# A change to a kernel

A Trainium2 kernel in raw Bass. Each change is traced through the code before it is run; then its result is given, and at the end why.

## The inputs

The reference program's inputs, by name, type and shape:

~~~text
x: float32 [2, 256, 512]
ctx_4096: float32 [2, 512, 512]
g_xattn: float32 [1]
g_ffn: float32 [1]
L0_xattn_x1_scale: float32 [1]
L0_xattn_x1_zp: float32 [1]
L0_xattn_x2_scale: float32 [1]
L0_xattn_x2_zp: float32 [1]
L0_ffn_w_gate: float32 [1376, 512]
L0_ffn_w_up: float32 [1376, 512]
L0_ffn_w_down: float32 [512, 1376]
~~~

## The kernel

This version passes the check below.

~~~python
from contextlib import ExitStack
import concourse.bass as bass
from concourse import mybir
F32 = mybir.dt.float32
BF16 = mybir.dt.bfloat16
F16 = mybir.dt.float16
I16 = mybir.dt.int16
ALU = mybir.AluOpType
ACT = mybir.ActivationFunctionType
AX_X = mybir.AxisListType.X
P = 128
F16_ZERO = 1536.0
ROUND = 1.5 * 2.0**23 + 0x6600
QMID = 128.0
LEVELS = 127.0
LN_EPS = 1e-5
CLIP = 1e-5
def gated_layer(nc, x, ctx, w_gate_t, w_up_t, w_down_t, params, out):
    B, S, H = x.shape
    K = ctx.shape[1]
    I = w_gate_t.shape[1]
    T = B * S // P
    TB = S // P
    C = H // P
    KC = K // P
    NB = -(-I // P)
    LAST = I - (NB - 1) * P
    IP = NB * P
    G = 3
    GW = -(-I // G)
    R = 5
    LOT = 4
    group = [(j * GW, min(I, (j + 1) * GW)) for j in range(G)]
    W_COUNT = float(I * H)
    assert K == H and H == 512 and LAST % 32 == 0 and TB == 2
    TURNS = [(0, 0), (0, 1), (0, 2), (1, 0), (1, 1), (0, 3), (1, 2), (1, 3)]
    WARM = [31, 16, 10, 6]
    out_part = [(t, 0, H) for t in range(T - 1)] + [(T - 1, 0, H // 2), (T - 1, H // 2, H)]
    down_part = [(0, 4), (4, 8), (8, NB)]
    with ExitStack() as stack:
        def sb(name, shape, dt):
            return stack.enter_context(nc.sbuf_tensor(name, shape, dt))
        def psum(name, shape, dt):
            return stack.enter_context(nc.psum_tensor(name, shape, dt))
        def sem(name):
            return stack.enter_context(nc.semaphore(name))
        prm = sb("prm", [P, 6], F32)
        gates = sb("gates", [P, 2], F32)
        inv_s = sb("inv_s", [P, 2], F32)
        mid_z = sb("mid_z", [P, 2], F32)
        neg_d = sb("neg_d", [P, 2], F32)
        c_attn = sb("c_attn", [P, 2], F32)
        c_mid = sb("c_mid", [P, 2], F32)
        c_kdd = sb("c_kdd", [P, 1], F32)
        tok_rest = sb("tok_rest", [P, T], F32)
        xs = sb("xs", [P, T, H], F32)
        xq32 = sb("xq32", [P, T, H], F32)
        xq16 = sb("xq16", [P, T, H], BF16)
        ctx32 = sb("ctx32", [P, B, KC, H], F32)
        ctxq = sb("ctxq", [P, B, KC, H], BF16)
        p1t = sb("p1t", [P, C, T * P], BF16)
        x2t = sb("x2t", [P, C, T * P], BF16)
        wg32 = sb("wg32", [P, C, I], F32)
        wu32 = sb("wu32", [P, C, I], F32)
        wd32 = sb("wd32", [P, NB, H], F32)
        wgq = sb("wgq", [P, C, I], BF16)
        wuq = sb("wuq", [P, C, I], BF16)
        wdq = sb("wdq", [P, NB, H], BF16)
        gated = sb("gated", [P, T, IP], F32)
        prod_t = sb("prod_t", [P, 2, NB, P], BF16)
        junk_c = sb("junk_c", [P, 1], F32)
        eps_c = sb("eps_c", [P, 1], F32)
        round_c = sb("round_c", [P, 1], F32)
        id_bf = sb("id_bf", [P, P], BF16)
        id_f16 = sb("id_f16", [P, P], F16)
        ones_bf = sb("ones_bf", [P, P], BF16)
        ones_32 = sb("ones_32", [P, P], F32)
        zeros = sb("zeros", [P, 512], BF16)
        stats = sb("stats", [P, 2, T, 6], F32)
        mv = sb("mv", [P, 2, T, 2], F32)
        ln = sb("ln", [P, 2, 8, T], F32)
        amax = sb("amax", [P, T], F32)
        isx = sb("isx", [P, T], F32)
        gated_f = sb("gated_f", [P, T], F32)
        gq = sb("gq", [P, 4, T], F32)
        c_out = sb("c_out", [P, T], F32)
        part = sb("part", [P, 3, C], F32)
        wmean = sb("wmean", [P, 3], F32)
        winv = sb("winv", [P, 3], F32)
        w_gu = sb("w_gu", [P, 1], F32)
        k_down = sb("k_down", [P, 1], F32)
        ring = [psum(f"ring{i}", [P, 512], F32) for i in range(R)]
        bank_t = [psum(f"bank_t{i}", [P, 1024], F16) for i in range(2)]
        bank_o = psum("bank_o", [P, 512], F32)
        col_bank = [bank_o, ring[T]]
        row_bank = ring[T - 1]
        def turned(t, dt):
            return bank_t[t % 2][:].bitcast(dt)[:, 0:C * P]
        prm_in = sem("prm_in")
        x_in = [sem(f"x_in{t}") for t in range(T)]
        ctx_in = [sem(f"ctx_in{i}") for i in range(2 * B)]
        w_in = [[sem(f"w{n}_in{i}") for i in range(C if n < 2 else len(down_part))] for n in range(3)]
        out_done = sem("out_done")
        consts_ready = sem("consts_ready")
        zeros_ready = sem("zeros_ready")
        pool_step = sem("pool_step")
        tanh_ready = sem("tanh_ready")
        prm_ready = sem("prm_ready")
        dve_step = sem("dve_step")
        var_ready = sem("var_ready")
        root_ready = sem("root_ready")
        norm1_ready = sem("norm1_ready")
        x_rounded = sem("x_rounded")
        x_rounded_act = sem("x_rounded_act")
        ctx_rounded_act = sem("ctx_rounded_act")
        ctx_rounded_pool = sem("ctx_rounded_pool")
        ctxq_ready = sem("ctxq_ready")
        xq_ready = sem("xq_ready")
        turned_ready = sem("turned_ready")
        p1t_ready = sem("p1t_ready")
        col_sums = sem("col_sums")
        row_sums = sem("row_sums")
        tok_rest_ready = sem("tok_rest_ready")
        rest_ready = sem("rest_ready")
        x_rest_dve = sem("x_rest_dve")
        x_rest_pool = sem("x_rest_pool")
        attn_ready = sem("attn_ready")
        x1_ready = sem("x1_ready")
        centred = sem("centred")
        x2_rounded = sem("x2_rounded")
        turned2_ready = sem("turned2_ready")
        x2t_ready = sem("x2t_ready")
        part_ready = sem("part_ready")
        total_ready = sem("total_ready")
        winv_ready = sem("winv_ready")
        w_rounded = [sem(f"w{n}_rounded") for n in range(2)]
        w_rounded_pool = [sem(f"w{n}_rounded_pool") for n in range(3)]
        w_rounded_act = sem("w_rounded_act")
        wq_ready = [sem(f"w{n}q_ready") for n in range(3)]
        gate_ready = sem("gate_ready")
        relu_ready = sem("relu_ready")
        square_ready = sem("square_ready")
        square_pool = sem("square_pool")
        up_ready = sem("up_ready")
        prod_ready = sem("prod_ready")
        pscale_ready = sem("pscale_ready")
        prod_rounded = sem("prod_rounded")
        prod_rounded_dve = sem("prod_rounded_dve")
        prod_turned = sem("prod_turned")
        prod_t_ready = [sem(f"prod_t_ready{h}") for h in range(2)]
        down_ready = sem("down_ready")
        out_ready = sem("out_ready")
        x_dram = x.rearrange("b (t p) h -> p (b t) h", p=P)
        out_dram = out.rearrange("b (t p) h -> p (b t) h", p=P)
        ctx_dram = ctx.rearrange("b (c p) n -> b p c n", p=P)
        gu_dram = [w.rearrange("(c p) i -> c p i", p=P) for w in (w_gate_t, w_up_t)]
        gu_32, gu_q = (wg32, wu32), (wgq, wuq)
        w_q16 = [w[:].bitcast(I16) for w in (wgq, wuq, wdq)]
        def piece(view, n, j):
            if n < 2:
                return view[:, :, group[j][0]:group[j][1]]
            return view[:, down_part[j][0]:down_part[j][1], :]
        def half_ctx(i):
            return i // 2, slice((i % 2) * KC // 2, (i % 2 + 1) * KC // 2)
        def blocks_of_lot(h):
            return (0, LOT) if h == 0 else (LOT, NB)
        round_on = [["dve", "pool", "act"], ["dve", "pool", "dve"], ["pool", "pool", "pool"]]
        sum_on = [["act"] * 4, ["act"] * 4, ["act"] * 3]
        def rounded_before(n, j):
            return round_on[n][:j + 1].count(round_on[n][j])
        def round_weights(eng, n, j):
            return eng.tensor_scalar(piece(w_q16[n], n, j), piece((wg32, wu32, wd32)[n], n, j),
                                     winv[:, n:n + 1], 0.0, ALU.mult, ALU.add)
        def summed(n, i):
            if n < 2:
                return gu_32[n][:, i, :], gu_q[n][:, i, :]
            lo, hi = down_part[i]
            return wd32[:, lo:hi, :], wdq[:, lo:hi, :]
        def weights_landed(eng, n, i):
            eng.wait_ge(w_in[n][i], 32 if (n, i) == (2, len(down_part) - 1) else 16)
        def turn_of(n, t, j):
            return TURNS.index((n, t)) * G + j
        def turn_of_down(t):
            return 2 * T * G + t - 1
        down_bank = [bank_o] + [ring[turn_of_down(t) % R] for t in range(1, T)]
        block = stack.enter_context(nc.Block())
        @block.sync
        def _(sp):
            for t in range(T):
                sp.dma_start(xs[:, t, :], x_dram[:, t, :]).then_inc(x_in[t], 16)
            for i in range(2 * B):
                b, rows = half_ctx(i)
                sp.dma_start(ctx32[:, b, rows, :], ctx_dram[b][:, rows, :]).then_inc(ctx_in[i], 16)
            for n in range(2):
                for c in range(C):
                    sp.dma_start(gu_32[n][:, c, :], gu_dram[n][c]).then_inc(w_in[n][c], 16)
            full = w_down_t[0:(NB - 1) * P].rearrange("(n p) h -> p n h", p=P)
            for i, (lo, hi) in enumerate(down_part):
                end = min(hi, NB - 1)
                sp.dma_start(wd32[:, lo:end, :], full[:, lo:end, :]).then_inc(w_in[2][i], 16)
            sp.dma_start(wd32[0:LAST, NB - 1, :], w_down_t[(NB - 1) * P:I, :]).then_inc(w_in[2][-1], 16)
            for i, (t, lo, hi) in enumerate(out_part):
                sp.wait_ge(out_ready, i + 1)
                sp.dma_start(out_dram[:, t, lo:hi], xs[:, t, lo:hi]).then_inc(out_done, 16)
            sp.wait_ge(out_done, 16 * len(out_part))
        @block.gpsimd
        def _(pool):
            g = nc.gpsimd
            g.memset(eps_c[:], LN_EPS)
            g.memset(round_c[:], ROUND)
            g.memset(part[:], 0.0)
            g.memset(ones_bf[:], 1.0)
            g.memset(id_bf[:], 0.0)
            g.memset(id_f16[:], 0.0)
            g.memset(ones_32[:], 1.0).then_inc(pool_step, 1)
            pool.wait_ge(pool_step, 1)
            for eye in (id_bf, id_f16):
                last = g.affine_select(out=eye[:], in_=eye[:], compare_op=ALU.not_equal, fill=1.0, base=0,
                                       pattern=[[-1, P]], channel_multiplier=1)
            last.then_inc(pool_step, 1)
            pool.wait_ge(pool_step, 2)
            g.memset(wd32[LAST:P, NB - 1, :], 0.0).then_inc(pool_step, 1)
            pool.wait_ge(pool_step, 3)
            for t in range(T):
                last = g.memset(gated[:, t, I:IP], ROUND)
            last.then_inc(consts_ready, 1)
            pool.wait_ge(prm_ready, 1)
            for i in (1, 3):
                b, rows = half_ctx(i)
                pool.wait_ge(ctx_in[i], 16)
                g.tensor_scalar(ctxq[:, b, rows, :].bitcast(I16), ctx32[:, b, rows, :], inv_s[:, 1:2],
                                neg_d[:, 1:2], ALU.mult, ALU.add).then_inc(ctx_rounded_pool, 1)
            for t in range(TB, T):
                pool.wait_ge(rest_ready, t + 1)
                g.tensor_tensor(xs[:, t, :], xs[:, t, :], xq32[:, t, :], ALU.add).then_inc(x_rest_pool, 1)
            for n in range(3):
                pool.wait_ge(winv_ready, n + 1)
                for j in range(len(round_on[n])):
                    if round_on[n][j] == "pool":
                        round_weights(g, n, j).then_inc(w_rounded_pool[n], 1)
            pool.wait_ge(relu_ready, T * G)
            g.tensor_tensor(gated[:, T - 1, 0:I], gated[:, T - 1, 0:I], gated[:, T - 1, 0:I],
                            ALU.mult).then_inc(square_pool, 1)
        @block.scalar
        def _(act):
            s = nc.scalar
            act.dma_start(prm[:], params.partition_broadcast(P)).then_inc(prm_in, 16)
            act.wait_ge(prm_in, 16)
            s.activation(gates[:], prm[:, 0:2], ACT.Tanh).then_inc(tanh_ready, 1)
            act.wait_ge(consts_ready, 1)
            s.activation(junk_c[:], eps_c[:], ACT.Sqrt)
            def sum_weights(n, i):
                weights_landed(act, n, i)
                src, dst = summed(n, i)
                s.activation(dst, src, ACT.Abs, accum_out=part[:, n, i:i + 1]).then_inc(part_ready, 1)
            def round_ctx(i):
                b, rows = half_ctx(i)
                act.wait_ge(ctx_in[i], 16)
                s.activation(ctxq[:, b, rows, :].bitcast(I16), ctx32[:, b, rows, :], ACT.Identity,
                             bias=neg_d[:, 1:2], scale=inv_s[:, 1:2]).then_inc(ctx_rounded_act, 1)
            def zero_point_rest(t):
                act.wait_ge(col_sums, t // TB + 1)
                act.wait_ge(tok_rest_ready, t // TB + 1)
                s.activation(xq32[:, t, :], col_bank[t // TB][:], ACT.Identity, bias=tok_rest[:, t:t + 1],
                             scale=c_mid[:, 0:1]).then_inc(rest_ready, 1)
            def centre(b):
                act.wait_ge(var_ready, b + 2)
                sl = slice(b * TB, (b + 1) * TB)
                s.activation(ln[:, 1, 1, sl], ln[:, 1, 0, sl], ACT.Sqrt).then_inc(root_ready, 1)
                for t in range(b * TB, (b + 1) * TB):
                    s.activation(xq32[:, t, :], xs[:, t, :], ACT.Identity,
                                 bias=ln[:, 1, 2, t:t + 1]).then_inc(centred, 1)
            def gate_relu(t):
                for j, (lo, hi) in enumerate(group):
                    act.wait_ge(gate_ready, t * G + j + 1)
                    s.activation(gated[:, t, lo:hi], ring[turn_of(0, t, j) % R][:, 0:hi - lo],
                                 ACT.Relu).then_inc(relu_ready, 1)
            def gate_square(t):
                act.wait_ge(relu_ready, (t + 1) * G)
                s.activation(gated[:, t, 0:I], gated[:, t, 0:I], ACT.Square).then_inc(square_ready, 1)
            def round_gate(j):
                act.wait_ge(winv_ready, 1)
                s.activation(piece(w_q16[0], 0, j), piece(wg32, 0, j), ACT.Copy,
                             scale=winv[:, 0:1]).then_inc(w_rounded_act, 1)
            def round_product(t):
                act.wait_ge(pscale_ready, t + 1)
                s.activation(gated[:, t, 0:I], gated[:, t, 0:I], ACT.Identity,
                             bias=round_c[:], scale=gq[:, 2, t:t + 1]).then_inc(prod_rounded, 1)
            def keep_product(t, h):
                act.wait_ge(prod_turned, 2 * t + h + 1)
                if h == 0 and t >= 2:
                    act.wait_ge(down_ready, t - 1)
                lo, hi = blocks_of_lot(h)
                s.activation(prod_t[:, t % 2, lo:hi, :],
                             bank_t[h][:, 0:(hi - lo) * P].rearrange("p (n q) -> p n q", q=P),
                             ACT.Copy, bias=-F16_ZERO).then_inc(prod_t_ready[h], 1)
            act.wait_ge(var_ready, 1)
            s.activation(ln[:, 0, 1, :], ln[:, 0, 0, :], ACT.Sqrt).then_inc(root_ready, 1)
            act.wait_ge(prm_ready, 1)
            round_ctx(0)
            act.wait_ge(norm1_ready, 1)
            for t in range(TB, T):
                s.activation(xq16[:, t, :].bitcast(I16), xs[:, t, :], ACT.Identity,
                             bias=ln[:, 0, 6, t:t + 1], scale=ln[:, 0, 5, t:t + 1]).then_inc(x_rounded_act, 1)
            round_ctx(2)
            zero_point_rest(0)
            zero_point_rest(1)
            sum_weights(0, 0)
            zero_point_rest(2)
            zero_point_rest(3)
            sum_weights(0, 1)
            centre(0)
            sum_weights(0, 2)
            sum_weights(0, 3)
            sum_weights(1, 0)
            sum_weights(1, 1)
            round_gate(2)
            centre(1)
            sum_weights(1, 2)
            sum_weights(1, 3)
            gate_relu(0)
            sum_weights(2, 0)
            gate_square(0)
            gate_relu(1)
            gate_relu(2)
            sum_weights(2, 1)
            sum_weights(2, 2)
            gate_square(1)
            gate_square(2)
            gate_relu(3)
            for t in range(T - 1):
                round_product(t)
                keep_product(t, 0)
                keep_product(t, 1)
            keep_product(T - 1, 0)
        @block.vector
        def _(dve):
            v = nc.vector
            steps = [0]
            def mark(ins):
                steps[0] += 1
                ins.then_inc(dve_step, 1)
                return steps[0]
            def link(ins):
                dve.wait_ge(dve_step, mark(ins))
            def stats_of(m, t):
                return mark(v.bn_stats(stats[:, m, t, :], xs[:, t, :]))
            v.memset(zeros[:], 0.0).then_inc(zeros_ready, 1)
            for t in range(TB):
                dve.wait_ge(x_in[t], 16)
                stats_of(0, t)
            dve.wait_ge(prm_in, 16)
            v.reciprocal(inv_s[:], prm[:, 2:4])
            v.tensor_scalar(neg_d[:], prm[:, 4:6], -QMID, None, ALU.add)
            mids = mark(v.tensor_scalar(mid_z[:], prm[:, 4:6], -1.0, QMID, ALU.mult, ALU.add))
            s1s2 = mark(v.tensor_scalar(c_attn[:, 0:1], prm[:, 2:3], prm[:, 3:4], None, ALU.mult))
            dve.wait_ge(dve_step, mids)
            v.tensor_scalar(c_kdd[:], mid_z[:, 0:1], mid_z[:, 1:2], float(K), ALU.mult,
                            ALU.mult).then_inc(prm_ready, 1)
            dve.wait_ge(tanh_ready, 1)
            dve.wait_ge(dve_step, s1s2)
            c_done = mark(v.tensor_tensor(c_attn[:, 1:2], c_attn[:, 0:1], gates[:, 0:1], ALU.mult))
            for t in range(TB, T):
                dve.wait_ge(x_in[t], 16)
                last = stats_of(0, t)
            dve.wait_ge(dve_step, c_done)
            v.tensor_scalar(c_mid[:], mid_z[:], c_attn[:, 1:2], None, ALU.mult)
            v.tensor_tensor(c_kdd[:], c_kdd[:], c_attn[:, 1:2], ALU.mult)
            dve.wait_ge(dve_step, last)
            for t in range(T):
                last = v.bn_aggr(mv[:, 0, t, :], stats[:, 0, t, :])
            link(last)
            def newton(m, sl, between=()):
                w = ln[:, m, :, sl]
                between = list(between)
                def step(ins):
                    n = mark(ins)
                    if between:
                        between.pop(0)()
                    dve.wait_ge(dve_step, n)
                step(v.reciprocal(w[:, 1], w[:, 1]))
                step(v.tensor_tensor(w[:, 3], w[:, 0], w[:, 1], ALU.mult))
                step(v.tensor_tensor(w[:, 3], w[:, 3], w[:, 1], ALU.mult))
                step(v.tensor_scalar(w[:, 3], w[:, 3], -0.5, 1.5, ALU.mult, ALU.add))
                step(v.tensor_tensor(w[:, 3], w[:, 3], w[:, 1], ALU.mult))
            every = slice(0, T)
            v.tensor_scalar(ln[:, 0, 0, :], mv[:, 0, :, 1], LN_EPS, None, ALU.add).then_inc(var_ready, 1)
            dve.wait_ge(root_ready, 1)
            newton(0, every)
            link(v.tensor_scalar(ln[:, 0, 5, :], ln[:, 0, 3, :], inv_s[:, 0:1], None, ALU.mult))
            link(v.tensor_tensor(ln[:, 0, 4, :], ln[:, 0, 5, :], mv[:, 0, :, 0], ALU.mult))
            v.tensor_scalar(ln[:, 0, 6, :], ln[:, 0, 4, :], -1.0, neg_d[:, 0:1], ALU.mult,
                            ALU.add).then_inc(norm1_ready, 1)
            dve.wait_ge(norm1_ready, 1)
            def round_x(t):
                v.tensor_scalar(xq16[:, t, :].bitcast(I16), xs[:, t, :], ln[:, 0, 5, t:t + 1],
                                ln[:, 0, 6, t:t + 1], ALU.mult, ALU.add).then_inc(x_rounded, 1)
            def clip_x(t):
                if t < TB:
                    dve.wait_ge(x_rounded, t + 1)
                else:
                    dve.wait_ge(x_rounded_act, t - TB + 1)
                v.tensor_scalar(xq16[:, t, :], xq16[:, t, :].bitcast(I16), -QMID, QMID - 1.0, ALU.max,
                                ALU.min).then_inc(xq_ready, 1)
            def clip_ctx(i):
                b, rows = half_ctx(i)
                dve.wait_ge((ctx_rounded_act, ctx_rounded_pool)[i % 2], i // 2 + 1)
                v.tensor_scalar(ctxq[:, b, rows, :], ctxq[:, b, rows, :].bitcast(I16), -QMID, QMID - 1.0,
                                ALU.max, ALU.min).then_inc(ctxq_ready, 1)
            def keep_p1t(t):
                dve.wait_ge(turned_ready, t + 1)
                v.tensor_copy(p1t[:, :, t * P:(t + 1) * P],
                              turned(t, BF16).rearrange("p (c q) -> p c q", q=P)).then_inc(p1t_ready, 1)
            def token_rest(b):
                dve.wait_ge(row_sums, b + 1)
                sl = slice(b * TB, (b + 1) * TB)
                v.tensor_scalar(tok_rest[:, sl], row_bank[:, sl], c_mid[:, 1:2], c_kdd[:], ALU.mult,
                                ALU.add).then_inc(tok_rest_ready, 1)
            def add_rest(t):
                dve.wait_ge(rest_ready, t + 1)
                v.tensor_tensor(xs[:, t, :], xs[:, t, :], xq32[:, t, :], ALU.add).then_inc(x_rest_dve, 1)
            def first_residual(t):
                dve.wait_ge(attn_ready, t + 1)
                if t < TB:
                    dve.wait_ge(x_rest_dve, t + 1)
                else:
                    dve.wait_ge(x_rest_pool, t - TB + 1)
                v.scalar_tensor_tensor(out=xs[:, t, :], in0=ring[t][:], scalar=c_attn[:, 1:2],
                                       in1=xs[:, t, :], op0=ALU.mult, op1=ALU.add).then_inc(x1_ready, 1)
            def x1_stats(t):
                dve.wait_ge(x1_ready, t + 1)
                return stats_of(1, t)
            def x1_moments(b, stats_done):
                sl = slice(b * TB, (b + 1) * TB)
                dve.wait_ge(dve_step, stats_done)
                for t in range(b * TB, (b + 1) * TB):
                    last = v.bn_aggr(mv[:, 1, t, :], stats[:, 1, t, :])
                link(last)
                v.tensor_scalar(ln[:, 1, 2, sl], mv[:, 1, sl, 0], -1.0, None, ALU.mult)
                v.tensor_scalar(ln[:, 1, 0, sl], mv[:, 1, sl, 1], LN_EPS, None, ALU.add).then_inc(var_ready, 1)
            def x1_amax(t):
                dve.wait_ge(centred, t + 1)
                return mark(v.tensor_reduce(amax[:, t:t + 1], xq32[:, t, :], AX_X, ALU.max,
                                            apply_absolute_value=True))
            def x1_scales(b, between=()):
                sl = slice(b * TB, (b + 1) * TB)
                w = ln[:, 1, :, sl]
                between = list(between)
                def step(ins):
                    n = mark(ins)
                    if between:
                        between.pop(0)()
                    dve.wait_ge(dve_step, n)
                step(v.tensor_tensor(w[:, 4], amax[:, sl], w[:, 3], ALU.mult))
                step(v.tensor_scalar(w[:, 4], w[:, 4], CLIP, None, ALU.max))
                step(v.reciprocal(w[:, 5], w[:, 4]))
                step(v.scalar_tensor_tensor(out=w[:, 6], in0=w[:, 5], scalar=LEVELS, in1=w[:, 3],
                                            op0=ALU.mult, op1=ALU.mult))
                v.tensor_scalar(isx[:, sl], w[:, 4], 1.0 / LEVELS, None, ALU.mult)
                for t in range(b * TB, (b + 1) * TB):
                    v.tensor_scalar(xq32[:, t, :], xq32[:, t, :], ln[:, 1, 6, t:t + 1], ROUND, ALU.mult,
                                    ALU.add).then_inc(x2_rounded, 1)
            def keep_x2t(t):
                dve.wait_ge(turned2_ready, t + 1)
                v.tensor_scalar(x2t[:, :, t * P:(t + 1) * P],
                                turned(t, F16).rearrange("p (c q) -> p c q", q=P), -F16_ZERO, None,
                                ALU.add).then_inc(x2t_ready, 1)
            def sum_weights(n, i):
                weights_landed(dve, n, i)
                v.tensor_reduce(part[:, n, i:i + 1], summed(n, i)[0],
                                AX_X, ALU.add, apply_absolute_value=True).then_inc(part_ready, 1)
            def weight_scale(n):
                dve.wait_ge(total_ready, n + 1)
                one = slice(n, n + 1)
                link(v.reduce_sum(wmean[:, one], bank_o[:, n * C:(n + 1) * C], AX_X))
                link(v.tensor_scalar(wmean[:, one], wmean[:, one], 1.0 / W_COUNT, CLIP, ALU.mult, ALU.max))
                v.reciprocal(winv[:, one], wmean[:, one]).then_inc(winv_ready, 1)
            def round_piece(n, j):
                dve.wait_ge(winv_ready, n + 1)
                round_weights(v, n, j).then_inc(w_rounded[n], 1)
            def clip_piece(n, j):
                if round_on[n][j] == "act":
                    dve.wait_ge(w_rounded_act, rounded_before(n, j))
                else:
                    dve.wait_ge((w_rounded_pool if round_on[n][j] == "pool" else w_rounded)[n], rounded_before(n, j))
                v.tensor_scalar(piece((wgq, wuq, wdq)[n], n, j), piece(w_q16[n], n, j), -1.0, 1.0, ALU.max,
                                ALU.min).then_inc(wq_ready[n], 1)
            for t in range(TB):
                round_x(t)
            for t in range(TB):
                clip_x(t)
            clip_ctx(0)
            for t in range(TB):
                keep_p1t(t)
            clip_ctx(1)
            for t in range(TB, T):
                clip_x(t)
            token_rest(0)
            for t in range(TB, T):
                keep_p1t(t)
            clip_ctx(2)
            clip_ctx(3)
            for t in range(TB):
                add_rest(t)
            token_rest(1)
            for t in range(TB):
                first_residual(t)
            for t in range(TB):
                last = x1_stats(t)
            x1_moments(0, last)
            first_residual(2)
            dve.wait_ge(root_ready, 2)
            last = []
            newton(1, slice(0, TB), [lambda: first_residual(3), lambda: last.append(x1_stats(2)),
                                     lambda: x1_amax(0), lambda: last.append(x1_amax(1))])
            dve.wait_ge(dve_step, last[1])
            x1_scales(0, [lambda: last.append(x1_stats(3)), lambda: weight_scale(0)])
            x1_moments(1, last[2])
            for t in range(TB):
                keep_x2t(t)
            round_piece(0, 0)
            clip_piece(0, 0)
            clip_piece(0, 1)
            dve.wait_ge(root_ready, 3)
            newton(1, slice(TB, T), [lambda: clip_piece(0, 2), lambda: x1_amax(2),
                                     lambda: last.append(x1_amax(3))])
            dve.wait_ge(dve_step, last[3])
            x1_scales(1)
            weight_scale(1)
            units = [mark(v.tensor_tensor(gated_f[:], isx[:], isx[:], ALU.mult))]
            dve.wait_ge(winv_ready, 2)
            units.append(mark(v.tensor_scalar(w_gu[:], wmean[:, 0:1], wmean[:, 0:1], wmean[:, 1:2], ALU.mult,
                                              ALU.mult)))
            round_piece(1, 0)
            for t in range(TB, T):
                keep_x2t(t)
            dve.wait_ge(dve_step, units[-1])
            units.append(mark(v.scalar_tensor_tensor(out=gated_f[:], in0=gated_f[:], scalar=w_gu[:], in1=isx[:],
                                                     op0=ALU.mult, op1=ALU.mult)))
            clip_piece(1, 0)
            clip_piece(1, 1)
            round_piece(1, 2)
            clip_piece(1, 2)
            dve.wait_ge(dve_step, units[-1])
            def gated_product(t, j):
                lo, hi = group[j]
                dve.wait_ge(up_ready, t * G + j + 1)
                if j == 0:
                    if t < T - 1:
                        dve.wait_ge(square_ready, t + 1)
                    else:
                        dve.wait_ge(square_pool, 1)
                v.tensor_tensor(gated[:, t, lo:hi], ring[turn_of(1, t, j) % R][:, 0:hi - lo],
                                gated[:, t, lo:hi], ALU.mult).then_inc(prod_ready, 1)
            def product_amax(t):
                dve.wait_ge(prod_ready, (t + 1) * G)
                return mark(v.tensor_reduce(gq[:, 0, t:t + 1], gated[:, t, 0:I], AX_X, ALU.max,
                                            apply_absolute_value=True))
            def product_scale(t, between):
                one = slice(t, t + 1)
                n = product_amax(t)
                between[0]()
                dve.wait_ge(dve_step, n)
                n = mark(v.tensor_scalar(gq[:, 0, one], gq[:, 0, one], gated_f[:, one], CLIP, ALU.mult, ALU.max))
                between[1]()
                dve.wait_ge(dve_step, n)
                n = mark(v.reciprocal(gq[:, 1, one], gq[:, 0, one]))
                between[2]()
                dve.wait_ge(dve_step, n)
                v.tensor_scalar(gq[:, 2, one], gq[:, 1, one], gated_f[:, one], LEVELS, ALU.mult,
                                ALU.mult).then_inc(pscale_ready, 1)
            def down_factor(t):
                return mark(v.tensor_scalar(c_out[:, t:t + 1], gq[:, 0, t:t + 1], k_down[:, 0:1], None, ALU.mult))
            def second_residual(i):
                t, lo, hi = out_part[i]
                dve.wait_ge(down_ready, t + 1)
                v.scalar_tensor_tensor(out=xs[:, t, lo:hi], in0=down_bank[t][:, lo:hi], scalar=c_out[:, t:t + 1],
                                       in1=xs[:, t, lo:hi], op0=ALU.mult, op1=ALU.add).then_inc(out_ready, 1)
            for j in range(G):
                gated_product(0, j)
            product_scale(0, [lambda: weight_scale(2), lambda: gated_product(1, 0), lambda: gated_product(1, 1)])
            gated_product(1, 2)
            dve.wait_ge(winv_ready, 3)
            k_done = mark(v.tensor_scalar(k_down[:], wmean[:, 2:3], gates[:, 1:2], 1.0 / LEVELS, ALU.mult,
                                          ALU.mult))
            clip_piece(2, 0)
            product_scale(1, [lambda: gated_product(2, 0), lambda: gated_product(2, 1), lambda: gated_product(2, 2)])
            clip_piece(2, 1)
            clip_piece(2, 2)
            product_scale(2, [lambda: gated_product(3, 0), lambda: gated_product(3, 1), lambda: gated_product(3, 2)])
            dve.wait_ge(dve_step, k_done)
            product_scale(3, [lambda: down_factor(0), lambda: down_factor(1), lambda: down_factor(2)])
            dve.wait_ge(pscale_ready, T)
            v.tensor_scalar(gated[:, T - 1, 0:I], gated[:, T - 1, 0:I], gq[:, 2, T - 1:T],
                            ROUND, ALU.mult, ALU.add).then_inc(prod_rounded_dve, 1)
            last = down_factor(3)
            second_residual(0)
            dve.wait_ge(prod_turned, 2 * T)
            dve.wait_ge(down_ready, T - 2)
            v.tensor_scalar(prod_t[:, (T - 1) % 2, LOT:NB, :],
                            bank_t[1][:, 0:(NB - LOT) * P].rearrange("p (n q) -> p n q", q=P),
                            -F16_ZERO, None, ALU.add).then_inc(prod_t_ready[1], 1)
            second_residual(1)
            dve.wait_ge(dve_step, last)
            for i in range(2, len(out_part)):
                second_residual(i)
        @block.tensor
        def _(pe):
            m = nc.tensor
            first_block = [lo for lo, _ in down_part]
            def turn_x(t):
                pe.wait_ge(xq_ready, t + 1)
                if t >= 2:
                    pe.wait_ge(p1t_ready, t - 1)
                o = turned(t, BF16)
                for c in range(C):
                    last = m.transpose(o[:, c * P:(c + 1) * P], xq16[:, t, c * P:(c + 1) * P], id_bf[:])
                last.then_inc(turned_ready, 1)
            def turn_x1(t):
                pe.wait_ge(x2_rounded, t + 1)
                if t >= 2:
                    pe.wait_ge(x2t_ready, t - 1)
                o = turned(t, F16)
                low = xq32[:, t, :].bitcast(F16).rearrange("p (h two) -> p h two", two=2)
                for c in range(C):
                    last = m.transpose(o[:, c * P:(c + 1) * P], low[:, c * P:(c + 1) * P, 0], id_f16[:])
                last.then_inc(turned2_ready, 1)
            def sum_columns(b):
                for c in range(KC):
                    if c % 2 == 0:
                        pe.wait_ge(ctxq_ready, 2 * b + c // 2 + 1)
                    last = m.matmul(col_bank[b][:], ones_bf[:], ctxq[:, b, c, :], start=(c == 0),
                                    stop=(c == KC - 1))
                last.then_inc(col_sums, 1)
            def sum_rows(b):
                for t in range(b * TB, (b + 1) * TB):
                    pe.wait_ge(p1t_ready, t + 1)
                    for c in range(C):
                        last = m.matmul(row_bank[:, t:t + 1], p1t[:, c, t * P:(t + 1) * P],
                                        ones_bf[:, 0:1], start=(c == 0), stop=(c == C - 1))
                last.then_inc(row_sums, 1)
            def attend(t):
                pe.wait_ge(p1t_ready, t + 1)
                if ring[t] is row_bank:
                    pe.wait_ge(tok_rest_ready, B)
                for c in range(KC):
                    last = m.matmul(ring[t][:], p1t[:, c, t * P:(t + 1) * P], ctxq[:, t // TB, c, :],
                                    start=(c == 0), stop=(c == KC - 1))
                last.then_inc(attn_ready, 1)
            def weight_total(n):
                pe.wait_ge(part_ready, (C, 2 * C, 2 * C + len(down_part))[n])
                m.matmul(bank_o[:, n * C:(n + 1) * C], ones_32[:], part[:, n, :], start=True,
                         stop=True).then_inc(total_ready, 1)
            def project(n, t):
                if n == 0:
                    pe.wait_ge(x2t_ready, t + 1)
                for j, (lo, hi) in enumerate(group):
                    turn = turn_of(n, t, j)
                    if turn < R:
                        pe.wait_ge(x1_ready, min(turn + 1, T))
                    else:
                        n0, t0 = TURNS[(turn - R) // G]
                        pe.wait_ge((relu_ready, prod_ready)[n0], t0 * G + (turn - R) % G + 1)
                    if t == 0:
                        pe.wait_ge(wq_ready[n], j + 1)
                    for c in range(C):
                        last = m.matmul(ring[turn % R][:, 0:hi - lo], x2t[:, c, t * P:(t + 1) * P],
                                        gu_q[n][:, c, lo:hi], start=(c == 0), stop=(c == C - 1))
                    last.then_inc((gate_ready, up_ready)[n], 1)
            def turn_product(t):
                if t < T - 1:
                    pe.wait_ge(prod_rounded, t + 1)
                else:
                    pe.wait_ge(prod_rounded_dve, 1)
                low = gated[:, t, :].bitcast(F16).rearrange("p (i two) -> p i two", two=2)
                for h in range(2):
                    if t >= 1:
                        pe.wait_ge(prod_t_ready[h], t)
                    lo, hi = blocks_of_lot(h)
                    for i in range(lo, hi):
                        last = m.transpose(bank_t[h][:, (i - lo) * P:(i - lo + 1) * P],
                                           low[:, i * P:(i + 1) * P, 0], id_f16[:])
                    last.then_inc(prod_turned, 1)
            def down(t, h):
                if t >= 1 and h == 0:
                    n0, t0 = TURNS[(turn_of_down(t) - R) // G]
                    pe.wait_ge((relu_ready, prod_ready)[n0], t0 * G + (turn_of_down(t) - R) % G + 1)
                pe.wait_ge(prod_t_ready[h], t + 1)
                lo, hi = blocks_of_lot(h)
                for i in range(lo, hi):
                    if t == 0 and i in first_block:
                        pe.wait_ge(wq_ready[2], first_block.index(i) + 1)
                    last = m.matmul(down_bank[t][:], prod_t[:, t % 2, i, :], wdq[:, i, :], start=(i == 0),
                                    stop=(i == NB - 1))
                if h == 1:
                    last.then_inc(down_ready, 1)
            def keep_warm(bank, n):
                for _ in range(n):
                    m.matmul(bank[:], zeros[:, 0:P], zeros[:], start=True, stop=True)
            pe.wait_ge(zeros_ready, 1)
            keep_warm(ring[0], WARM[0])
            pe.wait_ge(consts_ready, 1)
            for t in range(TB):
                turn_x(t)
            sum_rows(0)
            for t in range(TB, T):
                turn_x(t)
            sum_columns(0)
            attend(0)
            attend(1)
            sum_rows(1)
            sum_columns(1)
            attend(2)
            attend(3)
            pe.wait_ge(rest_ready, T)
            keep_warm(ring[T], WARM[1])
            weight_total(0)
            keep_warm(ring[T], WARM[2])
            for t in range(TB):
                turn_x1(t)
            keep_warm(ring[T], WARM[3])
            project(0, 0)
            weight_total(1)
            project(0, 1)
            for t in range(TB, T):
                turn_x1(t)
            project(0, 2)
            project(1, 0)
            project(1, 1)
            weight_total(2)
            project(0, 3)
            project(1, 2)
            turn_product(0)
            project(1, 3)
            down(0, 0)
            turn_product(1)
            down(0, 1)
            down(1, 0)
            down(1, 1)
            turn_product(2)
            down(2, 0)
            turn_product(3)
            down(2, 1)
            down(3, 0)
            down(3, 1)
def kernel(x, ctx_4096, g_xattn, g_ffn, L0_xattn_x1_scale, L0_xattn_x1_zp, L0_xattn_x2_scale,
           L0_xattn_x2_zp, L0_ffn_w_gate, L0_ffn_w_up, L0_ffn_w_down):
    import numpy as np
    import concourse.bacc as bacc
    from concourse.bass_utils import run_bass_kernel_spmd
    scalars = [g_xattn, g_ffn, L0_xattn_x1_scale, L0_xattn_x2_scale, L0_xattn_x1_zp, L0_xattn_x2_zp]
    arrays = {
        "x": np.ascontiguousarray(x),
        "ctx": np.ascontiguousarray(ctx_4096),
        "w_gate_t": np.ascontiguousarray(np.asarray(L0_ffn_w_gate).T),
        "w_up_t": np.ascontiguousarray(np.asarray(L0_ffn_w_up).T),
        "w_down_t": np.ascontiguousarray(np.asarray(L0_ffn_w_down).T),
        "params": np.concatenate([np.asarray(a).reshape(1) for a in scalars]),
    }
    nc = bacc.Bacc("TRN2", target_bir_lowering=False, num_devices=1)
    args = [nc.dram_tensor(name, a.shape, mybir.dt.from_np(a.dtype), kind="ExternalInput").ap()
            for name, a in arrays.items()]
    out = nc.dram_tensor("out", arrays["x"].shape, F32, kind="ExternalOutput").ap()
    gated_layer(nc, *args, out)
    return run_bass_kernel_spmd(nc, [arrays], core_ids=[0]).results[0]["out"]
~~~

## The check

Each version is built for the chip and then run in the instruction-level simulator with its race detector on. The run must end, and the outputs must be finite and agree with the reference within bounds. A version can fail by a data race, a semaphore race, a deadlock, NaN or inf, wrong values, a read of memory that it has not written, or a refusal by the build. The simulator fills memory that was never written with NaN and refuses most reads of bytes that still belong to an earlier tile. The race detector takes semaphore waits and drains, with what follows from them, as order. Queue order serves between TensorE's matmuls and transposes, except in the row-tile case below; on another engine it does not order a compute instruction's write after an earlier compute instruction's read, whatever the distance. It also counts as data races, when nothing orders them, two engines on one PSUM bank and 32-partition quadrant, reads included; two matmuls from different row tiles of one tiling mode into one bank and quadrant; and two Pool instructions in which different Q7 cores both read or both write the same 16 partitions, the cores being counted from each operand's start partition. A wait on an engine's compute instruction covers its earlier compute instructions. Most reads of SBUF or PSUM bytes last written under another tensor's name are refused, padding included.

## Change 1, to the kernel above

~~~diff
--- before.py
+++ after.py
@@ -34,7 +34,7 @@
     W_COUNT = float(I * H)
     assert K == H and H == 512 and LAST % 32 == 0 and TB == 2
     TURNS = [(0, 0), (0, 1), (0, 2), (1, 0), (1, 1), (0, 3), (1, 2), (1, 3)]
-    WARM = [31, 16, 10, 6]
+    WARM = [31, 12, 4, 4]
     out_part = [(t, 0, H) for t in range(T - 1)] + [(T - 1, 0, H // 2), (T - 1, H // 2, H)]
     down_part = [(0, 4), (4, 8), (8, NB)]
     with ExitStack() as stack:
@@ -140,7 +140,7 @@
         gate_ready = sem("gate_ready")
         relu_ready = sem("relu_ready")
         square_ready = sem("square_ready")
-        square_pool = sem("square_pool")
+        last_square_ready = sem("last_square_ready")
         up_ready = sem("up_ready")
         prod_ready = sem("prod_ready")
         pscale_ready = sem("pscale_ready")
@@ -164,7 +164,7 @@
             return i // 2, slice((i % 2) * KC // 2, (i % 2 + 1) * KC // 2)
         def blocks_of_lot(h):
             return (0, LOT) if h == 0 else (LOT, NB)
-        round_on = [["dve", "pool", "act"], ["dve", "pool", "dve"], ["pool", "pool", "pool"]]
+        round_on = [["dve", "pool", "dve"], ["dve", "pool", "dve"], ["pool", "pool", "pool"]]
         sum_on = [["act"] * 4, ["act"] * 4, ["act"] * 3]
         def rounded_before(n, j):
             return round_on[n][:j + 1].count(round_on[n][j])
@@ -237,10 +237,12 @@
                 pool.wait_ge(winv_ready, n + 1)
                 for j in range(len(round_on[n])):
                     if round_on[n][j] == "pool":
-                        round_weights(g, n, j).then_inc(w_rounded_pool[n], 1)
-            pool.wait_ge(relu_ready, T * G)
-            g.tensor_tensor(gated[:, T - 1, 0:I], gated[:, T - 1, 0:I], gated[:, T - 1, 0:I],
-                            ALU.mult).then_inc(square_pool, 1)
+                        src, dst = piece((wg32, wu32, wd32)[n], n, j), piece(w_q16[n], n, j)
+                        for c in range(0, src.shape[1], 2):
+                            end = min(c + 2, src.shape[1])
+                            last = g.tensor_scalar(dst[:, c:end, :], src[:, c:end, :], winv[:, n:n + 1], 0.0,
+                                                   ALU.mult, ALU.add)
+                        last.then_inc(w_rounded_pool[n], 1)
         @block.scalar
         def _(act):
             s = nc.scalar
@@ -278,6 +280,10 @@
             def gate_square(t):
                 act.wait_ge(relu_ready, (t + 1) * G)
                 s.activation(gated[:, t, 0:I], gated[:, t, 0:I], ACT.Square).then_inc(square_ready, 1)
+            def last_square(j):
+                lo, hi = group[j]
+                act.wait_ge(relu_ready, (T - 1) * G + j + 1)
+                s.activation(gated[:, T - 1, lo:hi], gated[:, T - 1, lo:hi], ACT.Square).then_inc(last_square_ready, 1)
             def round_gate(j):
                 act.wait_ge(winv_ready, 1)
                 s.activation(piece(w_q16[0], 0, j), piece(wg32, 0, j), ACT.Copy,
@@ -314,7 +320,6 @@
             sum_weights(0, 3)
             sum_weights(1, 0)
             sum_weights(1, 1)
-            round_gate(2)
             centre(1)
             sum_weights(1, 2)
             sum_weights(1, 3)
@@ -328,10 +333,18 @@
             gate_square(1)
             gate_square(2)
             gate_relu(3)
-            for t in range(T - 1):
-                round_product(t)
-                keep_product(t, 0)
-                keep_product(t, 1)
+            round_product(0)
+            last_square(0)
+            keep_product(0, 0)
+            keep_product(0, 1)
+            last_square(1)
+            round_product(1)
+            last_square(2)
+            keep_product(1, 0)
+            keep_product(1, 1)
+            round_product(2)
+            keep_product(2, 0)
+            keep_product(2, 1)
             keep_product(T - 1, 0)
         @block.vector
         def _(dve):
@@ -453,10 +466,10 @@
                     dve.wait_ge(dve_step, n)
                 step(v.tensor_tensor(w[:, 4], amax[:, sl], w[:, 3], ALU.mult))
                 step(v.tensor_scalar(w[:, 4], w[:, 4], CLIP, None, ALU.max))
+                v.tensor_scalar(isx[:, sl], w[:, 4], 1.0 / LEVELS, None, ALU.mult)
                 step(v.reciprocal(w[:, 5], w[:, 4]))
                 step(v.scalar_tensor_tensor(out=w[:, 6], in0=w[:, 5], scalar=LEVELS, in1=w[:, 3],
                                             op0=ALU.mult, op1=ALU.mult))
-                v.tensor_scalar(isx[:, sl], w[:, 4], 1.0 / LEVELS, None, ALU.mult)
                 for t in range(b * TB, (b + 1) * TB):
                     v.tensor_scalar(xq32[:, t, :], xq32[:, t, :], ln[:, 1, 6, t:t + 1], ROUND, ALU.mult,
                                     ALU.add).then_inc(x2_rounded, 1)
@@ -470,11 +483,19 @@
                 v.tensor_reduce(part[:, n, i:i + 1], summed(n, i)[0],
                                 AX_X, ALU.add, apply_absolute_value=True).then_inc(part_ready, 1)
             def weight_scale(n):
-                dve.wait_ge(total_ready, n + 1)
                 one = slice(n, n + 1)
-                link(v.reduce_sum(wmean[:, one], bank_o[:, n * C:(n + 1) * C], AX_X))
-                link(v.tensor_scalar(wmean[:, one], wmean[:, one], 1.0 / W_COUNT, CLIP, ALU.mult, ALU.max))
-                v.reciprocal(winv[:, one], wmean[:, one]).then_inc(winv_ready, 1)
+                done = []
+                def add_parts():
+                    dve.wait_ge(total_ready, n + 1)
+                    done.append(mark(v.reduce_sum(wmean[:, one], bank_o[:, n * C:(n + 1) * C], AX_X)))
+                def mean():
+                    dve.wait_ge(dve_step, done[0])
+                    done.append(mark(v.tensor_scalar(wmean[:, one], wmean[:, one], 1.0 / W_COUNT, CLIP, ALU.mult,
+                                                     ALU.max)))
+                def inverse():
+                    dve.wait_ge(dve_step, done[1])
+                    v.reciprocal(winv[:, one], wmean[:, one]).then_inc(winv_ready, 1)
+                return [add_parts, mean, inverse]
             def round_piece(n, j):
                 dve.wait_ge(winv_ready, n + 1)
                 round_weights(v, n, j).then_inc(w_rounded[n], 1)
@@ -514,26 +535,25 @@
             newton(1, slice(0, TB), [lambda: first_residual(3), lambda: last.append(x1_stats(2)),
                                      lambda: x1_amax(0), lambda: last.append(x1_amax(1))])
             dve.wait_ge(dve_step, last[1])
-            x1_scales(0, [lambda: last.append(x1_stats(3)), lambda: weight_scale(0)])
+            x1_scales(0, [lambda: last.append(x1_stats(3))] + weight_scale(0))
             x1_moments(1, last[2])
+            round_piece(0, 0)
             for t in range(TB):
                 keep_x2t(t)
-            round_piece(0, 0)
             clip_piece(0, 0)
-            clip_piece(0, 1)
             dve.wait_ge(root_ready, 3)
-            newton(1, slice(TB, T), [lambda: clip_piece(0, 2), lambda: x1_amax(2),
+            newton(1, slice(TB, T), [lambda: clip_piece(0, 1), lambda: round_piece(0, 2), lambda: clip_piece(0, 2),
+                          lambda: x1_amax(2),
                                      lambda: last.append(x1_amax(3))])
             dve.wait_ge(dve_step, last[3])
-            x1_scales(1)
-            weight_scale(1)
+            x1_scales(1, weight_scale(1))
             units = [mark(v.tensor_tensor(gated_f[:], isx[:], isx[:], ALU.mult))]
             dve.wait_ge(winv_ready, 2)
             units.append(mark(v.tensor_scalar(w_gu[:], wmean[:, 0:1], wmean[:, 0:1], wmean[:, 1:2], ALU.mult,
                                               ALU.mult)))
-            round_piece(1, 0)
             for t in range(TB, T):
                 keep_x2t(t)
+            round_piece(1, 0)
             dve.wait_ge(dve_step, units[-1])
             units.append(mark(v.scalar_tensor_tensor(out=gated_f[:], in0=gated_f[:], scalar=w_gu[:], in1=isx[:],
                                                      op0=ALU.mult, op1=ALU.mult)))
@@ -545,11 +565,10 @@
             def gated_product(t, j):
                 lo, hi = group[j]
                 dve.wait_ge(up_ready, t * G + j + 1)
-                if j == 0:
-                    if t < T - 1:
-                        dve.wait_ge(square_ready, t + 1)
-                    else:
-                        dve.wait_ge(square_pool, 1)
+                if t == T - 1:
+                    dve.wait_ge(last_square_ready, j + 1)
+                elif j == 0:
+                    dve.wait_ge(square_ready, t + 1)
                 v.tensor_tensor(gated[:, t, lo:hi], ring[turn_of(1, t, j) % R][:, 0:hi - lo],
                                 gated[:, t, lo:hi], ALU.mult).then_inc(prod_ready, 1)
             def product_amax(t):
@@ -578,16 +597,19 @@
                                        in1=xs[:, t, lo:hi], op0=ALU.mult, op1=ALU.add).then_inc(out_ready, 1)
             for j in range(G):
                 gated_product(0, j)
-            product_scale(0, [lambda: weight_scale(2), lambda: gated_product(1, 0), lambda: gated_product(1, 1)])
+            down_scale = weight_scale(2)
+            product_scale(0, [lambda: down_scale[0](),
+                              lambda: (down_scale[1](), gated_product(1, 0)),
+                              lambda: (down_scale[2](), gated_product(1, 1))])
             gated_product(1, 2)
             dve.wait_ge(winv_ready, 3)
             k_done = mark(v.tensor_scalar(k_down[:], wmean[:, 2:3], gates[:, 1:2], 1.0 / LEVELS, ALU.mult,
                                           ALU.mult))
-            clip_piece(2, 0)
-            product_scale(1, [lambda: gated_product(2, 0), lambda: gated_product(2, 1), lambda: gated_product(2, 2)])
+            product_scale(1, [lambda: (clip_piece(2, 0), gated_product(2, 0)), lambda: gated_product(2, 1),
+                              lambda: gated_product(2, 2)])
             clip_piece(2, 1)
-            clip_piece(2, 2)
-            product_scale(2, [lambda: gated_product(3, 0), lambda: gated_product(3, 1), lambda: gated_product(3, 2)])
+            product_scale(2, [lambda: (clip_piece(2, 2), gated_product(3, 0)), lambda: gated_product(3, 1),
+                              lambda: gated_product(3, 2)])
             dve.wait_ge(dve_step, k_done)
             product_scale(3, [lambda: down_factor(0), lambda: down_factor(1), lambda: down_factor(2)])
             dve.wait_ge(pscale_ready, T)
~~~

### Trace

1. Hunks in order.
 - `WARM` becomes `[31, 12, 4, 4]`: fewer dummy matmuls into `ring[T]`, that is `ring[4]`.
 - Semaphore `square_pool` becomes `last_square_ready`.
 - `round_on[0][2]` goes from "act" to "dve".
 - Pool rounding is split along dim 1 in steps of 2, with one increment on the last; the Pool square of `gated[:, T-1]` goes.
 - ScalarE gains `last_square(j)`, loses `round_gate(2)`, and its tail is spelled out.
 - `isx` is written before the reciprocal in `x1_scales`.
 - `weight_scale` returns three closures, interleaved into the `step` chains and `product_scale`.
 - `round_piece(0, 0)` moves up, `round_piece(0, 2)` is new, `round_piece(1, 0)` moves down.
 - `gated_product` waits per group for t = 3.
 - `clip_piece(2, 0)` and `clip_piece(2, 2)` move into `product_scale`.

2. WARM. The counts drop, but each call follows `pe.wait_ge(rest_ready, T)`, so ScalarE's reads of `col_bank[1]` = `ring[4]` are over. The next real user of that bank is turn 4, on the same TensorE queue with `start`. `ring[4]` holds nothing live in between.

3. Gate piece 2 on VectorE. Does the clip wait for the right count? `rounded_before(0, 2)` counts "dve" in `["dve", "pool", "dve"]`: 2. `round_piece(0, 0)` gives `w_rounded[0]` = 1, `round_piece(0, 2)` gives 2, in that queue order. `clip_piece(0, 0)` waits for 1. `w_rounded_act` has neither waiter nor increment left. ScalarE's Abs pass wrote junk into `wgq` earlier; it increments `part_ready`, `weight_total(0)` waits for 4, and VectorE waits on `total_ready` and `winv_ready` before rounding. That orders the overwrite.

4. The wait lost with `round_gate(2)` is ScalarE's `winv_ready` 1. Next comes `centre(1)`, which overwrites `xq32` tokens 2 and 3. Is Pool's read of them finished? `centre(1)` waits `var_ready` 3, from `x1_moments(1)`, after `x1_stats(3)`, after `first_residual(3)`, whose `dve.wait_ge(x_rest_pool, t - TB + 1)` needs both Pool adds. Closed. `sum_weights(1, 2)` writes `wuq`, whose rounding needs `total_ready` 2 and so comes later.

5. Pool split. For n < 2, dim 1 is C = 4: c = 0, 2. For n = 2 the pieces are 4, 4 and NB − 8 blocks; `min` handles an odd tail. Writes are disjoint, all operands start at partition 0, so each Q7 core keeps its own 16 partitions. A wait on the last instruction covers the earlier ones by the check's rule. Slicing an access pattern again is used already in `out_dram[:, t, lo:hi]`. Three increments still reach `w_rounded_pool[2]`, one each for the other two.

6. `x1_scales(0)` by hand, four steps. Step 1 issues w4, then `x1_stats(3)`. Step 2 issues the CLIP maximum, then `add_parts` waits `total_ready` 1 and marks. After step 2's wait `isx` reads a finished w4. Step 3 issues the reciprocal, then `mean` waits `done[0]`. Step 4 issues w6, then `inverse` waits `done[1]` and increments `winv_ready`. Four closures for four steps: none dropped. `last[2]` is `x1_stats(3)`, as `x1_moments(1, last[2])` expects.

7. Same-engine read-after-write on VectorE needs a wait or an explicit drain, as the Trainium skill's VectorE page says the automatic DRAIN after each op does not make it safe. `isx` carries no mark. For b = 1 it is followed by the marked reciprocal, whose `dve.wait_ge(dve_step, n)` covers it before `gated_f = isx * isx`. `wmean[:, 1:2]` for `w_gu` is covered by the wait on `done[1]` and by `winv_ready` 2. Both reads are ordered.

8. The second `newton` has five steps and five closures: `clip_piece(0, 1)`, `round_piece(0, 2)`, `clip_piece(0, 2)`, and two `x1_amax`. `last[3]` is `x1_amax(3)`. All run.

9. Deadlock at `weight_scale(1)`? `add_parts` now waits `total_ready` 2 inside `x1_scales(1)`, before `x2_rounded` 3 and 4. TensorE reaches `weight_total(1)` after `project(0, 0)`, which needs `x2t_ready` 1 and `wq_ready[0]` 3; all three clips precede on VectorE. `part_ready` 8 needs ScalarE past `centre(1)`, which needs only `var_ready` 3, and DMA. `turn_x1(2)` comes after `weight_total(1)`. No cycle.

10. `keep_x2t(2)`, `keep_x2t(3)` now precede `round_piece(1, 0)`. They need `turn_x1(2)`, `turn_x1(3)`, after `project(0, 1)`, whose turn 5 waits `relu_ready` 1 from ScalarE, after `sum_weights(1, 3)`. VectorE's rounding of the up weights is not needed until `project(1, 0)`.

11. `bank_o`, a PSUM bank TensorE writes and VectorE reads. `weight_total(1)` follows `project(0, 0)`, which waited on clips issued after `reduce_sum` of n = 0. `weight_total(2)` follows `project(1, 0)`, which waits `wq_ready[1]`, after the n = 1 sum. `down(0, 0)` waits `wq_ready[2]` 1, after `winv_ready` 3. Each write is behind the read.

12. `product_scale(0)`: amax, `add_parts` on `total_ready` 3. `weight_total(2)` follows `project(1, 1)`, turns 12 to 14, needing turns 7, 8 (`relu_ready` 8, 9) and 9 (`prod_ready` 1, already issued). Its `part_ready` 11 comes after `gate_relu(2)`. Then `mean`, `gated_product(1, 0)`, `inverse`, `gated_product(1, 1)`: freed turns 12 and 13 let `project(0, 3)` and `project(1, 2)` go.

13. Last square. `gate_relu(3)` gives `relu_ready` 10, 11, 12; `last_square(j)` waits 10 + j, so the in-place read is ordered. `gated_product(3, j)` waits `last_square_ready` j + 1, all increments by ScalarE in order. For t < 3, j = 1, 2 stay behind the wait at j = 0. Cycle? `last_square(1)` follows `keep_product(0, 1)`, needing `turn_product(0)`, needing `pscale_ready` 1. `last_square(2)` follows `round_product(1)`, needing `pscale_ready` 2, finished before `product_scale(2)` asks for `gated_product(3, 2)`. None.

14. Moved down clips. `clip_piece(2, 0)` in `product_scale(1)` needs Pool's `w_rounded_pool[2]` 1, and Pool waits only on `winv_ready` 3, passed. `down(0, 1)` needs `wq_ready[2]` 3 from `clip_piece(2, 2)` in `product_scale(2)`. Before that VectorE needs `up_ready` 9 from `project(1, 2)`, earlier on TensorE. `gated_product(3, 0)` needs `project(1, 3)`, which precedes `down(0, 0)` and waits at most `prod_ready` 7. `keep_product(1, 0)` needs `turn_product(1)`, behind `down(0, 0)`, which needs only `wq_ready[2]` 1. It drains.

15. Values: VectorE's multiply by `winv` with +0.0 into int16 is what gate piece 0 already uses; Square on ScalarE serves t < 3. The riskiest new access is VectorE's `gated_product(3, 2)` read of a group squared late on ScalarE, closed by `dve.wait_ge(last_square_ready, j + 1)`. No fault was found, so the forecast is a pass.

Verdict before the run: it passes the check (chance of passing: 91 in 100).

### Result

The version passed the check.

## Why change 1 passed

A near version failed with a data race:

~~~text
RaceCondition: Single-core race (core 0)
READ(isx) without proper synchronization with prior op WRITE(isx) which is DVE instruction #98, but this READ is only synchronized with DVE instructions through #97.
Prior Instruction I-427 : DVE TensorScalarPtr wait:S[dve_step]>=47 out=[dt.float32@isx_set+2:[[4, 128], [1, 2]]] in=[dt.float32@ln_set+50:[[64, 128], [1, 2]], 0.007874015748031496] op0=AluOpType.mult reverse0=False op1=AluOpType.bypass reverse1=False apply_transpose=False is_tensor_scalar_addr=False is_scalar_tensor_tensor=False is_tensor_tensor_scan=False negate_second_output=False 
[cut]
~~~

From that version to this one (the hunks that bear on the fault; 11 others are left out):

~~~diff
--- before.py
+++ after.py
@@ -454,8 +467,8 @@
                 step(v.tensor_tensor(w[:, 4], amax[:, sl], w[:, 3], ALU.mult))
                 step(v.tensor_scalar(w[:, 4], w[:, 4], CLIP, None, ALU.max))
+                v.tensor_scalar(isx[:, sl], w[:, 4], 1.0 / LEVELS, None, ALU.mult)
                 step(v.reciprocal(w[:, 5], w[:, 4]))
                 step(v.scalar_tensor_tensor(out=w[:, 6], in0=w[:, 5], scalar=LEVELS, in1=w[:, 3],
                                             op0=ALU.mult, op1=ALU.mult))
-                v.tensor_scalar(isx[:, sl], w[:, 4], 1.0 / LEVELS, None, ALU.mult)
                 for t in range(b * TB, (b + 1) * TB):
                     v.tensor_scalar(xq32[:, t, :], xq32[:, t, :], ln[:, 1, 6, t:t + 1], ROUND, ALU.mult,
~~~

The easiest place to break is the unmarked write of `isx`. It has no semaphore increment, and `units = [mark(v.tensor_tensor(gated_f[:], isx[:], isx[:], ALU.mult))]` reads it on VectorE.

In the kernel before the change, `weight_scale(1)` ran between the two, and its `link(v.reduce_sum(...))` supplied the wait. Change 1 moves that work inside the chain as `x1_scales(1, weight_scale(1))`.

The near version still wrote `isx` after the fourth `step`, so no marked instruction followed it before the read. Its message names the write to `isx_set+2`, the b = 1 pair, as DVE instruction #98, with the read covered only through #97, likely the `w[:, 6]` instruction.

Here the write stands before `step(v.reciprocal(w[:, 5], w[:, 4]))`. The mark and wait of that step cover it, by the check's rule that a wait on an engine's compute instruction covers its earlier compute instructions. `isx` itself reads `w[:, 4]` after the CLIP step's wait.

On a chip the near version's harm is unclear (not run). The VectorE page measures stale same-engine reads but says one intervening VectorE op removes them, and two `xq32` roundings stood between.

The trace in hindsight. The forecast was right. Step 7 decided it: the marked reciprocal covers `isx`, the very pair in the near version's message; step 15 nevertheless ranked `gated_product(3, 2)` as the riskiest access.

Step 12 is false in "freed turns 12 and 13 let `project(0, 3)` and `project(1, 2)` go". `project(1, 2)` has turns 18 to 20, which wait on turns 13, 14 and 15, so `prod_ready` 6 and `relu_ready` 10 are needed too.

Step 14 is false in "needs only `wq_ready[2]` 1": `down(0, 0)` also waits `prod_t_ready[0]` 1, from `keep_product(0, 0)`.

Neither slip makes a cycle, and the run ended, which settles the deadlock doubts of steps 9 to 14.

To carry over. When work is moved into an earlier chain on one engine, check whether its waits also ordered an unmarked write before a later read, and find the marked instruction after that write that now covers it.
